# A change to a kernel

A Trainium2 kernel in raw Bass for eight cores. Each change is traced through the code before it is run; then its result is given, and at the end why.

## The inputs

From the reference program:

~~~python
kernel_name = 'mk_decoder_preln_d1_seqx_r4_27d2e2'
~~~

The reference program's inputs, by name, type and shape, before any split over the cores:

~~~text
x: float32 [16, 256, 256]
ctx_1024: float32 [16, 256, 256]
mask_1x1xSxS2_ik0: int32 [1, 1, 256, 256]
L0_attn_Wq: float32 [256, 256]
L0_attn_Wk: float32 [256, 256]
L0_attn_Wv: float32 [256, 256]
L0_xattn_wq: float32 [256, 256]
L0_xattn_wk: float32 [256, 256]
L0_xattn_wv: float32 [256, 256]
L0_xattn_wo: float32 [256, 256]
L0_ffn_w1: float32 [8, 256, 128]
L0_ffn_b1: float32 [8, 128]
L0_ffn_w2: float32 [8, 128, 256]
L0_ffn_b2: float32 [8, 256]
L0_ffn_centroids: float32 [8, 256]
L0_ffn_w_route: float32 [8, 256]
~~~

## The kernel

This version passes the check below. Parts that the changes do not touch are left out, as marked.

~~~python
from contextlib import ExitStack
import concourse.bass as bass
from concourse import mybir
ALU = mybir.AluOpType
ACT = mybir.ActivationFunctionType
AX_X = mybir.AxisListType.X
F32 = mybir.dt.float32
F32R = mybir.dt.float32r
BF16 = mybir.dt.bfloat16
I32 = mybir.dt.int32
NCORES = 8
BATCHES = 16
NB = BATCHES // NCORES
P = 128
S = 256
T = S // P
D = 256
C = D // P
H = 16
DK = D // H
HC = P // DK
E = 8
DE = 128
EPS = 1e-5
MASKED = -float(2 ** 32)
LOWEST = -3.0e38
INV_SQRT_D = 1.0 / 16.0
INV_SQRT_DK = 0.25
NORM_MAX = 1e12
QROWS = 3 * DK
MROWS = QROWS + 1
STACK_AT = (0, P - MROWS)
STACK_END = (P - MROWS, P)
VW = 2 * DK
GROUP = 4
NGROUPS = NB * H // GROUP
NPROBS = 8
GROWS = 96
HEADS = NB * H
LAG = 8
PV_LAG = 2
STEPS = HEADS + LAG + PV_LAG
WARM = {"warm0": 21, "warm1": 2, "warm2": 1, "warm3": 3}
RAMP_WARM = [0, 2, 2, 2, 2, 2, 2, 2, 1, 2, 1, 1]
BEFORE = [("warm0", 0), ("wqk", 0), ("xT", 0), ("selfY", 0), ("warm1", 0), ("selfS", 0), ("selfV", 0), ("selfPT", 0),
          ("xT", 1), ("warm2", 0), ("selfO", 0), ("keys", 0), ("keys", 1), ("selfY", 1), ("alive", 0), ("x2T", 0),
          ("queries", 0), ("second_queries", 0), ("maskT", 0), ("selfS", 1), ("selfV", 1), ("values", 0), ("warm3", 0),
          ("selfPT", 1)]
BEFORE_BANK = {("wqk", 0): 0, ("xT", 0): 1, ("selfY", 0): 2, ("selfS", 0): 3, ("selfV", 0): 4, ("selfPT", 0): 6,
               ("xT", 1): 5, ("selfO", 0): 0, ("keys", 0): 1, ("keys", 1): 2, ("selfY", 1): 3, ("alive", 0): 4,
               ("x2T", 0): 5, ("queries", 0): 0, ("second_queries", 0): 6, ("maskT", 0): 4, ("selfS", 1): 3,
               ("selfV", 1): 5, ("values", 0): 4, ("selfPT", 1): 6}
DURING = {1: [("selfO", 1)], 2: [("values", 1)], 5: [("x2T", 1)], 7: [("queries", 1)],
          27: [("natural0", 0), ("natural1", 0)], 28: [("attT", 0)], 31: [("wo", 0)], 36: [("x3T", 0)],
          37: [("logits", 0)], 39: [("logitsT", 0)]}
MAX_STEP = {GROUP * g + GROUP: g for g in range(NGROUPS)}
PV_STEP = {GROUP * g + GROUP - 1 + LAG + PV_LAG: g for g in range(NGROUPS)}
AHEAD = {40: 1, 41: 1}
AFTER = [("hidden0", 0), ("hidden1", 0), ("natural0", 1), ("natural1", 1), ("hidden2", 0), ("gatesT", 0),
         ("rest2", 0), ("attT", 1), ("gate0", 0), ("gate1", 0), ("hidden3", 0), ("wo", 1), ("rest3", 0),
         ("gate2", 0), ("gate3", 0), ("sum0", 0), ("x3T", 1), ("sum1", 0), ("logits", 1), ("hidden0", 1),
         ("logitsT", 1), ("hidden1", 1), ("sum2", 0), ("hidden2", 1), ("gatesT", 1), ("rest2", 1), ("hidden3", 1),
         ("gate0", 1), ("gate1", 1), ("rest3", 1), ("gate2", 1), ("gate3", 1), ("sum0", 1), ("sum1", 1), ("sum2", 1)]
HALVED = {(f"hidden{name[4]}", b) for name, b in AFTER if name.startswith("rest")}
SUMS = [(e, part) for pair in range(E // 2) for part in range(2) for e in (2 * pair, 2 * pair + 1)]
SUMMED = {"sum0": SUMS[:9], "sum1": SUMS[9:12], "sum2": SUMS[12:]}
FREED = ("gate2", 1)
NBANKS = 7
CROSS_BANKS = (4, 5, 6)
def place_work():
    bank, turn, uses = {}, {}, [0] * NBANKS
    def put(item, k):
        bank[item] = k
        uses[k] += 1
        turn[item] = uses[k]
    for item in BEFORE:
        if item[0] not in WARM:
            put(item, BEFORE_BANK[item])
    before = list(uses)
    n = 0
    for step in range(STEPS):
        if step in MAX_STEP:
            put(("max", MAX_STEP[step]), CROSS_BANKS[n % len(CROSS_BANKS)])
            n += 1
        for item in DURING.get(step, []):
            put(item, CROSS_BANKS[n % len(CROSS_BANKS)])
            n += 1
# ... lines 88 to 97 left out
BANK, TURN, USES_BEFORE = place_work()
SPLIT = ("xT", "selfY", "selfV", "selfPT", "x2T", "attT", "x3T")
FIRST_QUERIES = ("queries", "second_queries")
WV_SELF, WQ, WK, WV, WO = range(5)
PAIRS = [i ^ HC for i in range(32)]
def wait(engine, semaphore, value):
    if value > 0:
        engine.wait_ge(semaphore, value)
def decoder_layer(nc, x, ctxT_in, mask, Wq, Wk, weights, w1, b1, w2, b2, cent, routes,
                  c_ident, c_onehot, c_cos, c_sin, out):
    with ExitStack() as stack:
        def sb(name, shape, dt=F32):
            return stack.enter_context(nc.sbuf_tensor(name, shape, dt))
        def parts(name, shape):
            return sb(name + "_hi", shape, F32R), sb(name + "_lo", shape, F32R)
        def bank(name):
            return stack.enter_context(nc.psum_tensor(name, [P, 2, 256], F32))
        def sem(name):
            return stack.enter_context(nc.semaphore(name))
# ... lines 117 to 119 left out
        work_ps = scores_ps + scoresT_ps + [bank(f"work{k}_ps") for k in range(len(CROSS_BANKS))]
        ident = sb("ident", [P, P])
        ident_b = sb("ident_b", [P, P], BF16)
        cos_k = sb("cos_k", [P, S])
# ... lines 124 to 172 left out
        kstack = sb("kstack", [P, H, S], F32R)
        qstack = sb("qstack", [P, NB, H, S], F32R)
        vals = [sb(f"vals{b}", [P, T, H, VW]) for b in range(NB)]
        maxima = sb("maxima", [P, NB, T, H])
        mrow = sb("mrow", [GROUP, 2, S], F32R)
        probs = sb("probs", [P, NPROBS, T, S])
        att = sb("att", [P, GROUP, S])
        att_rec = sb("att_rec", [P, NB, T, H])
        logits_s = sb("logits_s", [P, NB, S])
# ... lines 182 to 190 left out
        gatesT = [sb(f"gatesT{b}", [GROWS, S], F32R) for b in range(NB)]
        w2s = [qstack[:, 0, 8 * k:8 * k + 8, :] for k in range(2)]
        gated = [[t[:, 8 * k:8 * k + 8, :] for k in range(2)] for t in (kstack[:], qstack[:, 1])]
        hidden = [probs[:, 4 * b:4 * b + 4].rearrange("p a t s -> p (a t) s") for b in range(NB)]
# ... lines 195 to 244 left out
        k_paired, k_mixed, k_summed, k_rounded, k_split = (
            [sem(f"k{b}_{step}") for b in range(NB)] for step in ("paired", "mixed", "summed", "rounded", "split"))
        q_shuffled = sem("q_shuffled")
        q_turned = sem("q_turned")
# ... lines 249 to 254 left out
        k_stacked = [sem(f"k_stacked{b}{c}") for b in range(NB) for c in range(C)]
        q_stacked = [sem(f"q_stacked{b}{c}") for b in range(NB) for c in range(C)]
        scores_ready = sem("scores_ready")
        max_found = sem("max_found")
        mrow_loaded = [sem("mrow_even_loaded"), sem("mrow_odd_loaded")]
        scoresT_ready = sem("scoresT_ready")
        probs_ready = sem("probs_ready")
# ... lines 262 to 275 left out
        def W(name, b):
            return work_ps[BANK[name, b]]
        def begin(pe, name, b):
            wait(pe, work_copied[BANK[name, b]], TURN[name, b] - 1)
        def ready(engine, name, b):
            engine.wait_ge(work_ready[BANK[name, b]], TURN[name, b])
        def copied(engine, name, b):
            engine.wait_ge(work_copied[BANK[name, b]], TURN[name, b])
        def taken(ins, name, b):
            ins.then_inc(work_copied[BANK[name, b]], 1)
        def experts_parts(i):
            return [(t[:, i] if i < 2 else u[:, 4 * (i - 2):4 * (i - 1)]).rearrange("p a b -> p (a b)")
                    for t, u in zip(w1s, w2s)]
        first_mixed = probs[:, 0].rearrange("p t s -> p (t s)")
        def keys_raw(c):
            return rope[c][:, 1].bitcast(F32), rope[c][:, 0].bitcast(F32)
        def queries_parts(b):
            if b == 0:
                places = [probs[:, k].rearrange("p t s -> p (t s)") for k in range(2)]
                return [place.bitcast(F32R) for place in places], (places[1], places[0])
            places = [rope[0][:, k] for k in range(2)]
            return places, (places[1].bitcast(F32), places[0].bitcast(F32))
        block = stack.enter_context(nc.Block())
        @block.sync
        def _(sp):
            outv = out.rearrange("b (t p) d -> p b t d", p=P)
            xv = x.rearrange("b (t p) d -> p b t d", p=P)
            def load_weight(i):
                sp.dma_start(raw_weight[i], weights[i]).then_inc(weight_loaded[i], 16)
            sp.dma_start(xr[:, 0], xv[:, 0]).then_inc(x_loaded[0], 16)
            sp.dma_start(raw_qk[0], Wq.rearrange("(c p) d -> p c d", p=P)).then_inc(raw_loaded[0], 16)
            sp.dma_start(ident[:], c_ident).then_inc(loaded["ident"], 16)
            load_weight(WV_SELF)
            sp.dma_start(xr[:, 1], xv[:, 1]).then_inc(x_loaded[1], 16)
            load_weight(WK)
            for c in range(C):
                sp.dma_start(raw_ctx[:, c], ctxT_in[c]).then_inc(ctx_loaded[c], 16)
            sp.dma_start(raw_mask, mask.rearrange("a b (t p) k -> p (a b t) k", p=P)).then_inc(loaded["mask"], 16)
            sp.dma_start(cos_k[:], c_cos).then_inc(loaded["cos"], 16)
            sp.dma_start(sin_k[:], c_sin).then_inc(loaded["sin"], 16)
            load_weight(WQ)
            load_weight(WV)
            sp.dma_start(cent_s[:], cent).then_inc(loaded["cent"], 16)
            sp.wait_ge(minus_set, 1)
            sp.wait_ge(stacks_zeroed, 1)
            for b in range(NB):
                row = STACK_AT[b] + QROWS
                sp.dma_start(kstack[row:row + 1].bitcast(F32), minus[:].bitcast(F32)).then_inc(loaded["minus"], 16)
            sp.dma_start(raw_routes[:], routes).then_inc(loaded["routes"], 16)
            sp.dma_start(b1T[:], b1).then_inc(loaded["b1"], 16)
            load_weight(WO)
            sp.wait_ge(b2_zeroed, 1)
            for r in range(3):
                sp.dma_start(b2raw[32 * r:32 * r + E], b2).then_inc(b2_loaded, 16)
            def load_experts(i):
                wait(sp, experts_split, i)
                dst = raw_experts[:].rearrange("p (e j) -> p e j", e=E if i < 2 else E // 2)
                src = w1[:, i] if i < 2 else w2[:, 4 * (i - 2):4 * (i - 1)]
                sp.dma_start(dst, src).then_inc(experts_loaded[i], 16)
            load_experts(0)
            sp.dma_start(raw_onehot, c_onehot.rearrange("r (e p) -> r e p", e=E)).then_inc(loaded["onehot"], 16)
            def stack_part(j, b, c, r, src, semaphore):
                rows_ = slice(STACK_AT[b] + r, STACK_AT[b] + QROWS, 3)
                stack_ = kstack[rows_, HC * c:HC * c + HC] if j == 0 else qstack[rows_, b, HC * c:HC * c + HC]
                sp.dma_start(stack_.bitcast(F32), src.bitcast(F32)).then_inc(semaphore, 16)
            def stack_keys(b, c):
                for part, places, made in ((0, (0, 2), k_rounded), (1, (1,), k_split)):
                    sp.wait_ge(made[b], c + 1)
                    for r in places:
                        stack_part(0, b, c, r, rope[c][:, part, b * S:(b + 1) * S], k_stacked[C * b + c])
            def stack_queries(b, c):
                sp.wait_ge(stacks_zeroed, 2 + 2 * b + c)
                for part, places, made in ((0, (0, 1), q_rounded), (1, (2,), q_split)):
                    sp.wait_ge(made, C * b + c + 1)
                    for r in places:
                        stack_part(1, b, c, r, queries_parts(b)[0][part][:, c * S:(c + 1) * S], q_stacked[C * b + c])
            def send_maxima(g):
                b, h = divmod(GROUP * g, H)
                copied(sp, "max", g)
                sp.dma_start(qstack[STACK_AT[b] + QROWS:STACK_AT[b] + MROWS, b, h:h + GROUP].bitcast(F32),
                             mrow[:, g % 2].bitcast(F32)).then_inc(mrow_loaded[g % 2], 16)
            for c in range(C):
                stack_keys(0, c)
                stack_queries(0, c)
            for c in range(C):
                stack_keys(1, c)
            for g in range(NGROUPS):
                send_maxima(g)
                if g in (1, 3):
                    stack_queries(1, g // 2)
                if g in (2, 5, 7):
                    load_experts(1 + (2, 5, 7).index(g))
            for b in range(NB):
                for t in range(T):
                    copied(sp, f"out{t}", b)
                    sp.dma_start(outv[:, b, t], xr[:, b, t]).then_inc(stored, 16)
            sp.wait_ge(stored, 16 * NB * T)
        @block.gpsimd
        def _(pool):
            g = nc.gpsimd
            for t, value in ((half_c, 0.5), (three_c, 3.0), (sixteenth_c, 1.0 / 16.0), (power_c, -0.5),
                             (logit_scale, 1.0)):
                g.memset(t[:], value).then_inc(small_set, 1)
            pool.wait_ge(small_set, 5)
            g.memset(b2raw[:], 0.0).then_inc(b2_zeroed, 1)
            g.memset(minus[:].bitcast(F32), -1.0).then_inc(minus_set, 1)
            g.memset(kstack[:].bitcast(F32), 0.0).then_inc(stacks_zeroed, 1)
            def zero_queries(b, c):
                g.memset(qstack[:, b, HC * c:HC * c + HC].bitcast(F32), 0.0).then_inc(stacks_zeroed, 1)
            def root(l, b):
                n = NB * l + b
                pool.wait_ge(ln_var, n + 1)
                g.tensor_tensor(rs0[:, n, 0:2], var[:, n, 0:2], power_c[:, 0:2], ALU.pow).then_inc(ln_power, 1)
# ... lines 389 to 392 left out
                def then(ins):
                    done[0] += 1
                    ins.then_inc(cosn_ready, 1)
                    pool.wait_ge(cosn_ready, done[0])
# ... lines 397 to 406 left out
            def mask_bits():
                pool.wait_ge(loaded["mask"], 16)
                g.tensor_scalar(maskN[:], raw_mask, 0.0, MASKED, ALU.is_equal, ALU.mult).then_inc(mask_made, 1)
            def low_part(dst, src, hi):
                return g.tensor_tensor(dst, src, hi.bitcast(F32), ALU.subtract)
            def split_weight(i, nth):
                pool.wait_ge(weights_rounded, nth)
                low_part(wT[1][:, i], raw_weight[i], wT[0][:, i]).then_inc(weights_split[i], 1)
            def split_context(c):
                pool.wait_ge(ctx_rounded, c + 1)
                low_part(ctxT[1][:, c], raw_ctx[:, c], ctxT[0][:, c]).then_inc(ctx_split, 1)
            def mix_keys(b, c):
                pool.wait_ge(k_paired[b], c + 1)
                pool.wait_ge(loaded["sin"], 16)
                pairs = keys_raw(c)[1][:, b * S:(b + 1) * S]
                g.tensor_tensor(pairs, pairs, sin_k[:], ALU.mult).then_inc(k_mixed[b], 1)
            def sum_keys(b, c):
                turned, pairs = (t[:, b * S:(b + 1) * S] for t in keys_raw(c))
                pool.wait_ge(k_mixed[b], c + 1)
                if b == 0:
                    pool.wait_ge(k_turned, c + 1)
                else:
                    copied(pool, "keys", c)
                g.tensor_tensor(turned, turned, pairs, ALU.add).then_inc(k_summed[b], 1)
            def split_keys(b, c):
                k = slice(b * S, (b + 1) * S)
                pool.wait_ge(k_rounded[b], c + 1)
                low_part(rope[c][:, 1, k], keys_raw(c)[0][:, k], rope[c][:, 0, k]).then_inc(k_split[b], 1)
            def turn_queries(b):
                (hi, lo), (turned, pairs) = queries_parts(b)
                copied(pool, "alive", 0)
                for c in range(C):
# ... lines 439 to 442 left out
                    if c == C - 1:
                        copied(pool, "queries", b)
                    else:
                        pool.wait_ge(q_turned_first, 1)
                    g.tensor_tensor(turned[:, k], turned[:, k], pairs[:, k], ALU.add).then_inc(q_summed, 1)
                    pool.wait_ge(q_rounded, C * b + c + 1)
                    low_part(lo[:, k], turned[:, k], hi[:, k]).then_inc(q_split, 1)
            def split_experts(i):
                pool.wait_ge(experts_rounded, i + 1)
                hi, lo = experts_parts(i)
                low_part(lo, raw_experts[:], hi).then_inc(experts_split, 1)
            def low_gated(b, i):
                pool.wait_ge(gated_rounded, 4 * b + i + 1)
                k = slice(2 * i, 2 * i + 2)
                low_part(gated[b][1][:, k], hidden[b][:, k], gated[b][0][:, k]).then_inc(gated_split[b][i], 1)
            def centroid_norms():
                v = cent_n[:, 1:2]
                pool.wait_ge(cent_square, 2)
                g.tensor_tensor(cent_n[:, 2:3], v, power_c[0:E, 0:1], ALU.pow).then_inc(cent_newton, 1)
                pool.wait_ge(cent_newton, 1)
                g.tensor_tensor(cent_n[:, 3:4], cent_n[:, 2:3], cent_n[:, 2:3], ALU.mult).then_inc(cent_newton, 1)
                pool.wait_ge(cent_newton, 2)
                g.tensor_tensor(cent_n[:, 4:5], cent_n[:, 3:4], v, ALU.mult).then_inc(cent_newton, 1)
                pool.wait_ge(cent_newton, 3)
                g.tensor_scalar(cent_n[:, 5:6], cent_n[:, 4:5], -0.5, 1.5, ALU.mult, ALU.add).then_inc(cent_newton, 1)
                pool.wait_ge(cent_newton, 4)
                g.tensor_tensor(logit_scale[0:E], cent_n[:, 5:6], cent_n[:, 2:3], ALU.mult).then_inc(cent_newton, 1)
            root(0, 0)
            pool.wait_ge(loaded["ident"], 16)
            g.tensor_copy(ident_b[:], ident[:]).then_inc(ident_rounded, 1)
            pool.wait_ge(xn_ready[0], 1)
            zero_queries(0, 0)
# ... lines 475 to 526 left out
        def _(act):
# ... lines 528 to 530 left out
            def round_weight(i):
                act.wait_ge(weight_loaded[i], 16)
                a.copy(wT[0][:, i], raw_weight[i]).then_inc(weights_rounded, 1)
            def round_context(c):
                act.wait_ge(ctx_loaded[c], 16)
                a.copy(ctxT[0][:, c], raw_ctx[:, c]).then_inc(ctx_rounded, 1)
            def round_experts(i):
                act.wait_ge(experts_loaded[i], 16)
                a.copy(experts_parts(i)[0], raw_experts[:]).then_inc(experts_rounded, 1)
            def round_out(name, b):
                ready(act, name, b)
                hi, lo = parts_of[name][b]
                a.copy(hi[:], W(name, b)[:]).then_inc(rounded[name], 1)
            def round_keys(b, c):
                k = slice(b * S, (b + 1) * S)
                act.wait_ge(k_summed[b], c + 1)
                a.copy(rope[c][:, 0, k], keys_raw(c)[0][:, k]).then_inc(k_rounded[b], 1)
            def centre(l, b):
                n = NB * l + b
                act.wait_ge(ln_var, n + 1)
                for t in range(T):
                    last = a.activation(rows[b][:, t], xr[:, b, t], ACT.Identity, bias=neg_mean[:, n, t:t + 1])
                last.then_inc(ln_centred, 1)
            def scale_rows(l, b):
                n = NB * l + b
                act.wait_ge(ln_centred, l + 1)
                act.wait_ge(ln_newton, 3 * n + 3)
                for t in range(T):
                    last = a.activation(rows[b][:, t], rows[b][:, t], ACT.Copy, scale=rstd[:, n, t:t + 1])
                last.then_inc(xn_ready[b], 1)
            def round_queries(b, c):
                act.wait_ge(q_summed, C * b + c + 1)
                k = slice(c * S, (c + 1) * S)
                (hi, lo), (turned, pairs) = queries_parts(b)
                a.copy(hi[:, k], W(FIRST_QUERIES[c], 0)[:, 0] if b == 0 else turned[:, k]).then_inc(q_rounded, 1)
            def copy_values(b):
                ready(act, "values", b)
                act.wait_ge(vals_set, b + 1)
                taken(a.copy(vals[b][:, :, :, 0:DK], W("values", b)[:].rearrange("p t (h d) -> p t h d", h=H)),
                      "values", b)
            def spread_alive():
                act.wait_ge(mask_made, 2)
                for t in range(T):
                    a.activation(alive_b[:, t], dead[:, t:t + 1].to_broadcast([P, P]), ACT.Copy, bias=1.0,
                                 scale=1.0 / MASKED).then_inc(alive_spread, 1)
            def make_mask():
                act.wait_ge(mask_made, 2)
                for t in range(T):
                    a.activation(maskN[:, t], maskN[:, t], ACT.Identity, bias=dead[:, t:t + 1]).then_inc(
                        mask_ready, 1)
            def copy_mask():
                ready(act, "maskT", 0)
                taken(a.copy(maskT[:], W("maskT", 0)[:]), "maskT", 0)
            def self_softmax(b):
                act.wait_ge(self_bias_ready, b + 1)
                for t in range(T):
                    last = a.activation(rows[b][:, t], W("selfS", b)[:, t], ACT.Exp, bias=self_bias[:, b, t:t + 1],
                                        accum_out=self_sum[:, b, t:t + 1])
                taken(last, "selfS", b)
            def softmax(i):
                act.wait_ge(scoresT_ready, i + 1)
                if i == 0:
                    for w in weights_split:
                        act.wait_ge(w, 1)
                wait(act, pv_done, (i - NPROBS) // GROUP + 1)
                a.activation(probs[:, i % NPROBS], scoresT_ps[i % 2][:], ACT.Exp, scale=INV_SQRT_DK).then_inc(
                    probs_ready, 1)
            def round_maxima(g):
                ready(act, "max", g)
                wait(act, mrow_loaded[g % 2], 16 * (g // 2))
                taken(a.copy(mrow[:, g % 2], W("max", g)[0:GROUP, 0, :]), "max", g)
            def copy_attention(k):
                act.wait_ge(pv_done, 2 * k + 2)
                half = k % 2
                if half == 0 and k:
                    copied(act, "natural1", 0)
                a.copy(att[:, 2 * half:2 * half + 2, :], pv_ps[:]).then_inc(att_copied, 1)
            def scaled_logits(b):
                ready(act, "logits", b)
                act.wait_ge(vals_set, 4)
                act.wait_ge(cent_newton, 5)
                taken(a.activation(logits_s[0:2 * E, b], W("logits", b)[0:2 * E, 0, :], ACT.Copy,
                                   scale=logit_scale[:]), "logits", b)
            def gate_exponentials(b):
                act.wait_ge(gate_shift, b + 1)
                a.activation(expd[:, b], shifted[:, b], ACT.Exp).then_inc(gate_exp, 1)
            def gates_out(b):
                ready(act, "gatesT", b)
                a.copy(gatesT[b][:], W("gatesT", b)[0:GROWS, 0, :]).then_inc(gatesT_rounded, 1)
            def expert_rows(b, i):
                name = f"hidden{i}"
                ready(act, name, b)
                for k in range(2):
                    e = 2 * i + k
                    last = a.activation(hidden[b][:, e], W(name, b)[:, k], ACT.Gelu, bias=b1T[:, e:e + 1])
                taken(last, name, b)
            def round_gated(b, i):
                copied(act, f"gate{i}", b)
                a.copy(gated[b][0][:, 2 * i:2 * i + 2], hidden[b][:, 2 * i:2 * i + 2]).then_inc(gated_rounded, 1)
            act.wait_ge(work_ready[BANK["wqk", 0]], TURN["wqk", 0])
            a.activation(wqk[0][:], W("wqk", 0)[:], ACT.Copy, scale=INV_SQRT_D).then_inc(wqk_rounded, 1)
# ... lines 632 to 660 left out
            round_weight(WO)
            act.wait_ge(loaded["routes"], 16)
            a.copy(cwT[0][:], raw_routes[:]).then_inc(routes_rounded, 1)
            def round_constants():
                act.wait_ge(b2_loaded, 48)
                a.copy(b2s[:], b2raw[:]).then_inc(b2_rounded, 1)
                act.wait_ge(loaded["b1"], 16)
                act.wait_ge(loaded["onehot"], 16)
                a.copy(onehot[:], raw_onehot).then_inc(onehot_rounded, 1)
            round_constants()
            centre(1, 1)
            during = {2: [lambda: copy_values(1)], 3: [lambda: scale_rows(1, 1)], 5: [lambda: round_out("x2T", 1)],
                      6: [lambda: round_experts(0)],
                      8: [lambda: round_queries(1, 0)], 11: [lambda: round_queries(1, 1)],
                      20: [lambda: round_experts(1)], 28: [lambda: round_out("attT", 0)],
                      36: [lambda: round_out("x3T", 0)], 37: [lambda: scaled_logits(0)],
                      41: [lambda: gate_exponentials(0)], 42: [lambda: a.preload_act_table(ACT.Gelu)]}
            for step in range(STEPS + 1):
                for k in range(NGROUPS // 2):
                    if PV_STEP.get(step - 1) == 2 * k + 1:
                        copy_attention(k)
                if 0 <= step - LAG < HEADS:
                    softmax(step - LAG)
                if step in MAX_STEP:
                    round_maxima(MAX_STEP[step])
                for action in during.get(step, []):
                    action()
            act.wait_ge(pv_done, NGROUPS)
            expert_rows(0, 0)
            gates_out(0)
            expert_rows(0, 1)
            round_out("attT", 1)
            round_gated(0, 0)
            expert_rows(0, 2)
            round_gated(0, 1)
            expert_rows(0, 3)
            a.preload_act_table(ACT.Exp)
            round_gated(0, 2)
            round_out("x3T", 1)
            round_gated(0, 3)
            scaled_logits(1)
            gate_exponentials(1)
            a.preload_act_table(ACT.Gelu)
            expert_rows(1, 0)
# ... lines 705 to 713 left out
        def _(dve):
            v = nc.vector
            def carry(i):
                v.memset(carrier[:, i:i + 1], 0.0)
            def moments(l, b):
# ... lines 719 to 721 left out
                elif l == 1:
                    copied(dve, "selfO", b)
                else:
                    copied(dve, "wo", b)
                carry(0)
# ... lines 727 to 735 left out
                if l == 2:
                    v.tensor_scalar(var[:, n, 2:4], mv[:, n, 0:2, 1], 1e-37, None, ALU.max)
                if l < 2 and b == 1:
                    v.tensor_scalar(neg_mean[:, n, 0:2], mv[:, n, 0:2, 0], -1.0, None, ALU.mult)
# ... lines 740 to 762 left out
            def split_out(name, b):
                dve.wait_ge(rounded[name], b + 1)
                hi, lo = parts_of[name][b]
                taken(v.tensor_tensor(lo[:], W(name, b)[:], hi[:].bitcast(F32), ALU.subtract), name, b)
            def find_alive():
                dve.wait_ge(mask_made, 1)
                v.tensor_reduce(dead[:], maskN[:], AX_X, ALU.max, negate=True).then_inc(mask_made, 1)
            def turned_masks():
                ready(dve, "alive", 0)
                dve.wait_ge(loaded["cos"], 16)
                dve.wait_ge(loaded["sin"], 16)
                v.tensor_tensor(cos_q[:], cos_k[:], W("alive", 0)[:, 0, :], ALU.mult)
                taken(v.tensor_tensor(sin_q[:], sin_k[:], W("alive", 0)[:, 0, :], ALU.mult), "alive", 0)
            def self_maximum(b):
                ready(dve, "selfS", b)
                v.tensor_reduce(self_bias[:, b], W("selfS", b)[:], AX_X, ALU.max, negate=True).then_inc(
                    self_bias_ready, 1)
            def add_self_attention(b):
                copied(dve, "selfS", b)
                v.reciprocal(self_rec[:, b], self_sum[:, b]).then_inc(self_rec_ready, 1)
                dve.wait_ge(self_rec_ready, b + 1)
                ready(dve, "selfO", b)
                for t in range(T):
                    last = v.scalar_tensor_tensor(xr[:, b, t], W("selfO", b)[:, t], self_rec[:, b, t:t + 1],
                                                  xr[:, b, t], ALU.mult, ALU.add)
                taken(last, "selfO", b)
            def turn_keys(b, c):
                k = slice(b * S, (b + 1) * S)
                turned, pairs = (t[:, k] for t in keys_raw(c))
                ready(dve, "keys", c)
                dve.wait_ge(loaded["cos"], 16)
                v.stream_shuffle(pairs, W("keys", c)[:, b], PAIRS).then_inc(k_paired[b], 1)
                ins = v.tensor_tensor(turned, W("keys", c)[:, b], cos_k[:], ALU.mult)
                if b == 0:
                    ins.then_inc(k_turned, 1)
                else:
                    taken(ins, "keys", c)
            def pair_first_queries(c):
                ready(dve, FIRST_QUERIES[c], 0)
                ps = W(FIRST_QUERIES[c], 0)
                v.stream_shuffle(ps[:, 1], ps[:, 0], PAIRS).then_inc(q_shuffled, 1)
            def turn_first_queries(c):
                dve.wait_ge(q_shuffled, c + 1)
                ps = W(FIRST_QUERIES[c], 0)
                v.tensor_tensor(ps[:, 0], ps[:, 0], cos_q[:], ALU.mult).then_inc(q_turned, 1)
            def mix_first_queries(c):
                dve.wait_ge(q_shuffled, c + 1)
                ps = W(FIRST_QUERIES[c], 0)
                v.tensor_tensor(first_mixed[:, c * S:(c + 1) * S], ps[:, 1], sin_q[:], ALU.mult).then_inc(q_mixed, 1)
            def sum_first_queries(c):
                dve.wait_ge(q_turned, c + 1)
                dve.wait_ge(q_mixed, c + 1)
                ps = W(FIRST_QUERIES[c], 0)
                v.tensor_tensor(ps[:, 0], ps[:, 0], first_mixed[:, c * S:(c + 1) * S], ALU.add).then_inc(q_summed, 1)
            def split_first_queries(c):
                dve.wait_ge(q_rounded, c + 1)
                k = slice(c * S, (c + 1) * S)
                hi, lo = queries_parts(0)[0]
                ps = W(FIRST_QUERIES[c], 0)
                v.tensor_tensor(lo[:, k], ps[:, 0], hi[:, k].bitcast(F32), ALU.subtract).then_inc(q_split, 1)
                dve.wait_ge(q_split, c + 1)
                taken(v.memset(carrier[:, 6 + c:7 + c], 0.0), FIRST_QUERIES[c], 0)
# ... lines 825 to 838 left out
            def head_max(i):
                b, h = divmod(i, H)
                dve.wait_ge(scores_ready, i + 1)
                if i == 0:
                    dve.wait_ge(mask_ready, T)
                carry(2 + i % 2)
                for t in range(T):
                    ps = scores_ps[i % 2][:, t]
                    last = v.tensor_tensor_reduce(ps, ps, maskN[:, t], 1.0, LOWEST, ALU.add, ALU.max,
                                                  maxima[:, b, t, h:h + 1])
                last.then_inc(max_found, 1)
            def normalise_attention(b, t):
                name = f"natural{t}"
                ready(dve, name, b)
                heads = W(name, b)[:].rearrange("p a (g w) -> p (a g) w", w=VW)
                v.reciprocal(att_rec[:, b, t], heads[:, :, DK]).then_inc(att_rec_ready, 1)
                dve.wait_ge(att_rec_ready, T * b + t + 1)
                taken(v.tensor_tensor(rows[b][:, t].rearrange("p (h d) -> p h d", h=H), heads[:, :, 0:DK],
                                      att_rec[:, b, t].unsqueeze(2).to_broadcast([P, H, DK]), ALU.mult), name, b)
            def add_attention(b):
                ready(dve, "wo", b)
                taken(v.tensor_tensor(xr[:, b], xr[:, b], W("wo", b)[:], ALU.add), "wo", b)
# ... lines 861 to 895 left out
            def gates_low_part(b):
                dve.wait_ge(gatesT_rounded, b + 1)
                taken(v.tensor_tensor(gatesT[b][32:32 + E], W("gatesT", b)[32:32 + E, 0, :],
                                      gatesT[b][32:32 + E].bitcast(F32), ALU.subtract), "gatesT", b)
            def apply_gate(b, i):
                name = f"gate{i}"
                copied(dve, f"hidden{i}", b)
                ready(dve, name, b)
                k = slice(2 * i, 2 * i + 2)
                taken(v.tensor_tensor(hidden[b][:, k], hidden[b][:, k], W(name, b)[:], ALU.mult), name, b)
            def round_experts(i):
                dve.wait_ge(experts_loaded[i], 16)
                v.tensor_copy(experts_parts(i)[0], raw_experts[:]).then_inc(experts_rounded, 1)
            def low_gated(b, i):
                dve.wait_ge(gated_rounded, 4 * b + i + 1)
                k = slice(2 * i, 2 * i + 2)
                v.tensor_tensor(gated[b][1][:, k], hidden[b][:, k], gated[b][0][:, k].bitcast(F32),
                                ALU.subtract).then_inc(gated_split[b][i], 1)
            def add_experts(b, t):
                name = f"out{t}"
                ready(dve, name, b)
                taken(v.tensor_tensor(xr[:, b, t], xr[:, b, t], W(name, b)[:, 0], ALU.add), name, b)
# ... lines 918 to 954 left out
            def centroid_squares():
                dve.wait_ge(loaded["cent"], 16)
                carry(5)
                v.tensor_tensor_reduce(cent_sq[:], cent_s[:], cent_s[:], 1.0, 0.0, ALU.mult, ALU.add,
                                       cent_n[:, 0:1]).then_inc(cent_square, 1)
                dve.wait_ge(cent_square, 1)
                v.tensor_scalar(cent_n[:, 1:2], cent_n[:, 0:1], 1e-24, None, ALU.max).then_inc(cent_square, 1)
            during = {1: [lambda: add_self_attention(1)], 2: [lambda: moments(1, 1)], 3: [lambda: normalise(1, 1)],
                      5: [lambda: split_out("x2T", 1)], 7: [lambda: pair_queries(1)], 18: [centroid_squares],
# ... lines 964 to 1001 left out
        def _(pe):
            t_ = nc.tensor
            def transposed(dst, src):
                for c in range(C):
                    for t in range(T):
                        last = t_.transpose(dst[:, c, t * P:(t + 1) * P], src[:, t, c * P:(c + 1) * P], ident[:])
                return last
            def accumulate(dst, factors):
                terms = []
                for left, right in factors:
                    terms += [(left[0], right[0]), (left[0], right[1]), (left[1], right[0])]
                for i, (left, right) in enumerate(terms):
                    last = t_.matmul(dst, left, right, start=i == 0, stop=i == len(terms) - 1)
                return last
            def product(dst, left, right, late=1, low_ready=None, other_ready=None):
                other, low = ((0, 1), (1, 0)) if late == 0 else ((1, 0), (0, 1))
                for ready_, (l, r) in ((None, (0, 0)), (other_ready, other), (low_ready, low)):
                    if ready_:
                        ready_()
                    for m in range(2):
                        for c in range(C):
                            last = t_.matmul(dst[:, m], left[l][:, c, m * P:(m + 1) * P], right[r][:, c, :],
                                             start=(l, r, m, c) == (0, 0, 0, 0),
                                             stop=(l, r) == low and m == 1 and c == C - 1)
                return last
            def first_queries():
# ... lines 1028 to 1031 left out
                for l, r in ((0, 0), (1, 0), (0, 1)):
                    if r == 1:
                        copied(pe, "x2T", 0)
                    for m, name in enumerate(FIRST_QUERIES):
                        for c in range(C):
                            last = t_.matmul(W(name, 0)[:, 0], wq[l][:, c, m * P:(m + 1) * P], x2T[0][r][:, c, :],
                                             start=(l, r, c) == (0, 0, 0), stop=r == 1 and c == C - 1)
                        if r == 1:
                            last.then_inc(work_ready[BANK[name, 0]], 1)
            def weight(i):
                pe.wait_ge(weights_split[i], 1)
                return [t[:, i] for t in wT]
            def of_batch(b):
                return [t[:, :, b * S:(b + 1) * S] for t in ctxT]
            def make_wqk(ps):
                for w in raw_loaded:
                    pe.wait_ge(w, 16)
                for m in range(2):
                    for c in range(C):
                        last = t_.matmul(ps[:, m], raw_qk[0][:, c, m * P:(m + 1) * P], raw_qk[1][:, c, :],
                                         start=c == 0, stop=c == C - 1)
                return last
            def keep_warm(n):
                for _ in range(n):
                    t_.matmul(pv_ps[:].rearrange("p a b -> p (a b)"), nc.const_aps.tensor(1.0, [P, P], BF16),
                              nc.const_aps.tensor(1.0, [P, 2 * S], BF16), start=True, stop=True)
            def work(name, b, halves=(0, 1)):
# ... lines 1059 to 1063 left out
                elif name in ("xT", "x2T", "x3T"):
                    pe.wait_ge(xn_ready[b], ("xT", "x2T", "x3T").index(name) + 1)
                    pe.wait_ge(loaded["ident"], 16)
                    last = transposed(ps, rows[b])
                elif name == "selfY":
# ... lines 1069 to 1084 left out
                    pe.wait_ge(ctx_split, C)
                    wk = weight(WK)
                    last = accumulate(ps[:].rearrange("p b t -> p (b t)"),
                                      [([w[:, c, b * P:(b + 1) * P] for w in wk], [x_[:, c, :] for x_ in ctxT])
                                       for c in range(C)])
                elif name == "values":
                    last = product(ps, of_batch(b), weight(WV))
                elif (name, b) == ("queries", 0):
                    first_queries()
                    return
                elif name == "queries":
                    pe.wait_ge(rounded["x2T"], b + 1)
                    last = product(ps, weight(WQ), x2T[b], 1, lambda: copied(pe, "x2T", b))
                elif name == "alive":
                    pe.wait_ge(alive_spread, T)
                    for t in range(T):
                        last = t_.matmul(ps[:, 0, t * P:(t + 1) * P], alive_b[:, t], ident[:], start=True, stop=True)
                elif name == "maskT":
                    pe.wait_ge(mask_ready, T)
                    last = transposed(ps, maskN[:])
                elif name == "max":
                    pe.wait_ge(max_found, GROUP * b + GROUP)
                    batch, h = divmod(GROUP * b, H)
                    for t in range(T):
                        last = t_.transpose(ps[0:GROUP, 0, t * P:(t + 1) * P], maxima[:, batch, t, h:h + GROUP], ident[:])
                elif name.startswith("natural"):
                    t = int(name[7])
                    pe.wait_ge(att_copied, 2 * b + 2)
                    flat = ps[:].rearrange("p a b -> p (a b)")
                    for g in range(GROUP):
                        last = t_.transpose(flat[:, g * P:(g + 1) * P], att[:, g, t * P:(t + 1) * P], ident[:])
                elif name == "attT":
                    for t in range(T):
                        copied(pe, f"natural{t}", b)
                    last = transposed(ps, rows[b])
                elif name == "wo":
                    pe.wait_ge(rounded["attT"], b + 1)
                    last = product(ps, attT[b], weight(WO), 0, lambda: copied(pe, "attT", b))
                elif name == "logits":
                    pe.wait_ge(rounded["x3T"], b + 1)
                    pe.wait_ge(routes_split, 1)
                    for w, x_ in ((0, 0), (1, 0), (0, 1)):
                        if x_:
                            copied(pe, "x3T", b)
                        for c in range(C):
                            last = t_.matmul(ps[0:2 * E, 0, :], cwT[w][:, c, :], x3T[b][x_][:, c, :],
                                             start=(w, x_, c) == (0, 0, 0), stop=x_ == 1 and c == C - 1)
                elif name == "logitsT":
                    copied(pe, "logits", b)
                    for t in range(T):
                        last = t_.transpose(ps[:, 0, t * P:(t + 1) * P], logits_s[:, b, t * P:(t + 1) * P], ident[:])
                elif name == "gatesT":
                    pe.wait_ge(gates_ready, b + 1)
                    for t in range(T):
                        last = t_.transpose(ps[0:GROWS, 0, t * P:(t + 1) * P], gates[:, b, t, :], ident[:])
                elif name.startswith("hidden"):
                    i = int(name[6])
# ... lines 1142 to 1146 left out
                elif name.startswith("gate"):
# ... lines 1148 to 1150 left out
                    for k in range(2):
                        last = t_.matmul(ps[:, k], onehot[:, 2 * i + k, :], gatesT[b][:], start=True, stop=True)
                if halves[-1] == 1:
                    last.then_inc(work_ready[BANK[name, b]], 1)
            def sum_experts(b, products):
                if products[0] == SUMS[0]:
# ... lines 1157 to 1161 left out
                    for t in range(T):
                        t_.matmul(W(f"out{t}", b)[:, 0], gatesT[b][:, t * P:(t + 1) * P], b2s[:], start=True, stop=False)
                pieces = [(e, part, t) for e, part in products for t in range(T)]
                if b == NB - 1 and products[-1] == SUMS[-1]:
                    pieces.sort(key=lambda piece: piece[2])
                for e, part, t in pieces:
                    if e % 2 == 0 and t == 0:
                        if part == 0:
                            pe.wait_ge(gated_rounded, 4 * b + e // 2 + 1)
                        else:
                            pe.wait_ge(gated_split[b][e // 2], 1)
                    for w in w2s[:2 - part]:
                        last = t_.matmul(W(f"out{t}", b)[:, 0], gated[b][part][:, e, t * P:(t + 1) * P], w[:, e, :],
                                         start=False, stop=(e, part) == SUMS[-1])
                    if (e, part) == SUMS[-1]:
                        last.then_inc(work_ready[BANK[f"out{t}", b]], 1)
            def scores(i):
                b, h = divmod(i, H)
                if h % HC == 0:
                    pe.wait_ge(k_stacked[C * b + h // HC], 48)
                    pe.wait_ge(q_stacked[C * b + h // HC], 48)
                if i < 2:
                    wait(pe, work_copied[i], USES_BEFORE[i])
                wait(pe, max_found, i - 1)
                for t in range(T):
                    last = t_.matmul(scores_ps[i % 2][:, t], qstack[0:STACK_END[b], b, h, t * P:(t + 1) * P],
                                     kstack[0:STACK_END[b], h, :],
                                     start=True, stop=True)
                last.then_inc(scores_ready, 1)
            def scoresT(i):
                b, h = divmod(i, H)
                g = i // GROUP
                if i % GROUP == 0:
                    pe.wait_ge(mrow_loaded[g % 2], 16 * (g // 2 + 1))
                if i == 0:
                    pe.wait_ge(loaded["minus"], 16 * NB)
                    copied(pe, "maskT", 0)
                    pe.wait_ge(ident_rounded, 1)
                if i < 2:
                    wait(pe, work_copied[2 + i], USES_BEFORE[2 + i])
                wait(pe, probs_ready, i - 1)
                for t in range(T):
                    t_.matmul(scoresT_ps[i % 2][:, t], kstack[0:STACK_END[b], h, t * P:(t + 1) * P],
                              qstack[0:STACK_END[b], b, h, :],
                              start=True, stop=False)
                    last = t_.matmul(scoresT_ps[i % 2][:, t], ident_b[:], maskT[:, t], start=False, stop=True)
                last.then_inc(scoresT_ready, 1)
            def attend(g):
                b, h0 = divmod(GROUP * g, H)
                pe.wait_ge(probs_ready, GROUP * g + GROUP)
                if g % 2 == 0:
                    wait(pe, att_copied, g // 2)
                if g % (H // GROUP) == 0:
                    copied(pe, "values", b)
                for t in range(T):
                    for j in range(GROUP):
                        last = t_.matmul(pv_ps[VW * j:VW * j + VW, g % 2], vals[b][:, t, h0 + j, :],
                                         probs[:, (GROUP * g + j) % NPROBS, t], start=t == 0, stop=t == T - 1)
                last.then_inc(pv_done, 1)
            for name, b in BEFORE:
                if name in WARM:
                    keep_warm(WARM[name])
                elif name == "second_queries":
                    continue
                else:
                    work(name, b)
            for step in range(STEPS):
                if step < HEADS:
                    scores(step)
                if step < len(RAMP_WARM):
                    keep_warm(RAMP_WARM[step])
                if 0 <= step - LAG < HEADS:
                    scoresT(step - LAG)
                if step in MAX_STEP:
                    work("max", MAX_STEP[step])
                if step in PV_STEP:
                    attend(PV_STEP[step])
                for name, b in DURING.get(step, []):
                    work(name, b)
                for k in range(AHEAD.get(step, 0)):
                    work(*AFTER[sum(n for s_, n in AHEAD.items() if s_ < step) + k])
            for name, b in AFTER[sum(AHEAD.values()):]:
                if name.startswith("sum"):
                    sum_experts(b, SUMMED[name])
                elif name.startswith("rest"):
                    work(f"hidden{name[4]}", b, (1,))
                elif (name, b) in HALVED:
                    work(name, b, (0,))
                else:
                    work(name, b)
def shape_constants():
    import numpy as np
    ident = np.eye(P, dtype=np.float32)
    onehot = np.zeros((GROWS, E, P), np.float32)
    for e in range(E):
# ... lines 1257 to 1262 left out
    sin = np.repeat(np.sin(angle).astype(np.float32) * sign, HC, axis=0)
    return {"c_ident": ident, "c_onehot": onehot.reshape(GROWS, E * P), "c_cos": cos, "c_sin": sin}
def kernel(x, ctx_1024, mask_1x1xSxS2_ik0, L0_attn_Wq, L0_attn_Wk, L0_attn_Wv, L0_xattn_wq, L0_xattn_wk, L0_xattn_wv,
           L0_xattn_wo, L0_ffn_w1, L0_ffn_b1, L0_ffn_w2, L0_ffn_b2, L0_ffn_centroids, L0_ffn_w_route):
# ... lines 1267 to 1270 left out
    def turned(w):
        return np.asarray(w).T.reshape(C, P, -1).transpose(1, 0, 2)
    def dims_first(w):
        return np.asarray(w).reshape(C, HC, DK, D).transpose(0, 2, 1, 3).reshape(D, D)
# ... lines 1275 to 1287 left out
    }
    whole = {name: np.ascontiguousarray(a) for name, a in whole.items()}
    per_core = []
    for core in range(NCORES):
# ... lines 1292 to 1298 left out
    args = [nc.dram_tensor(f"in_{name}", per_core[0][name].shape, _mybir.dt.from_np(per_core[0][name].dtype),
                           kind="ExternalInput").ap() for name in names]
    args.append(nc.dram_tensor("out_dram", (NB, S, D), F32, kind="ExternalOutput").ap())
# ... lines 1302 to 1306 left out
~~~

## The check

Each version is built for the chip and then run in the instruction-level simulator with its race detector on. The run must end, and the outputs must be finite and agree with the reference within bounds. A version can fail by a data race, a semaphore race, a deadlock, NaN or inf, wrong values, a read of memory that it has not written, or a refusal by the build. The simulator fills memory that was never written with NaN and refuses most reads of bytes that still belong to an earlier tile.

## Change 1, to the kernel above

~~~diff
--- before.py
+++ after.py
@@ -38,8 +38,12 @@
 GROWS = 96
 HEADS = NB * H
 LAG = 8
+PAIR_LAG = 6
 PV_LAG = 2
 STEPS = HEADS + LAG + PV_LAG
+MAX_GROUPS = [(0, 2), (2, 2), (4, 2), (6, 2)] + [(h, GROUP) for h in range(8, HEADS, GROUP)]
+MAX_GROUP_OF = {h: g for g, (h, n) in enumerate(MAX_GROUPS)}
+SCOREST_STEP = {h + (PAIR_LAG if h < 8 else LAG): h for h in range(HEADS)}
 WARM = {"warm0": 21, "warm1": 2, "warm2": 1, "warm3": 3}
 RAMP_WARM = [0, 2, 2, 2, 2, 2, 2, 2, 1, 2, 1, 1]
 BEFORE = [("warm0", 0), ("wqk", 0), ("xT", 0), ("selfY", 0), ("warm1", 0), ("selfS", 0), ("selfV", 0), ("selfPT", 0),
@@ -53,8 +57,8 @@
 DURING = {1: [("selfO", 1)], 2: [("values", 1)], 5: [("x2T", 1)], 7: [("queries", 1)],
           27: [("natural0", 0), ("natural1", 0)], 28: [("attT", 0)], 31: [("wo", 0)], 36: [("x3T", 0)],
           37: [("logits", 0)], 39: [("logitsT", 0)]}
-MAX_STEP = {GROUP * g + GROUP: g for g in range(NGROUPS)}
-PV_STEP = {GROUP * g + GROUP - 1 + LAG + PV_LAG: g for g in range(NGROUPS)}
+MAX_STEP = {h + n: g for g, (h, n) in enumerate(MAX_GROUPS)}
+PV_STEP = {step + PV_LAG: h // GROUP for step, h in SCOREST_STEP.items() if h % GROUP == GROUP - 1}
 AHEAD = {40: 1, 41: 1}
 AFTER = [("hidden0", 0), ("hidden1", 0), ("natural0", 1), ("natural1", 1), ("hidden2", 0), ("gatesT", 0),
          ("rest2", 0), ("attT", 1), ("gate0", 0), ("gate1", 0), ("hidden3", 0), ("wo", 1), ("rest3", 0),
@@ -350,21 +354,22 @@
                     for r in places:
                         stack_part(1, b, c, r, queries_parts(b)[0][part][:, c * S:(c + 1) * S], q_stacked[C * b + c])
             def send_maxima(g):
-                b, h = divmod(GROUP * g, H)
+                i, n = MAX_GROUPS[g]
+                b, h = divmod(i, H)
                 copied(sp, "max", g)
-                sp.dma_start(qstack[STACK_AT[b] + QROWS:STACK_AT[b] + MROWS, b, h:h + GROUP].bitcast(F32),
-                             mrow[:, g % 2].bitcast(F32)).then_inc(mrow_loaded[g % 2], 16)
+                sp.dma_start(qstack[STACK_AT[b] + QROWS:STACK_AT[b] + MROWS, b, h:h + n].bitcast(F32),
+                             mrow[0:n, g % 2].bitcast(F32)).then_inc(mrow_loaded[g % 2], 16)
             for c in range(C):
                 stack_keys(0, c)
                 stack_queries(0, c)
             for c in range(C):
                 stack_keys(1, c)
-            for g in range(NGROUPS):
+            for g, (h, n) in enumerate(MAX_GROUPS):
                 send_maxima(g)
-                if g in (1, 3):
-                    stack_queries(1, g // 2)
-                if g in (2, 5, 7):
-                    load_experts(1 + (2, 5, 7).index(g))
+                if h + n in (8, 16):
+                    stack_queries(1, (h + n) // 8 - 1)
+                if h + n in (12, 24, 32):
+                    load_experts(1 + (12, 24, 32).index(h + n))
             for b in range(NB):
                 for t in range(T):
                     copied(sp, f"out{t}", b)
@@ -592,13 +597,16 @@
                 if i == 0:
                     for w in weights_split:
                         act.wait_ge(w, 1)
+                    for c in range(C):
+                        act.wait_ge(q_stacked[c], 48)
                 wait(act, pv_done, (i - NPROBS) // GROUP + 1)
                 a.activation(probs[:, i % NPROBS], scoresT_ps[i % 2][:], ACT.Exp, scale=INV_SQRT_DK).then_inc(
                     probs_ready, 1)
             def round_maxima(g):
                 ready(act, "max", g)
                 wait(act, mrow_loaded[g % 2], 16 * (g // 2))
-                taken(a.copy(mrow[:, g % 2], W("max", g)[0:GROUP, 0, :]), "max", g)
+                n = MAX_GROUPS[g][1]
+                taken(a.copy(mrow[0:n, g % 2], W("max", g)[0:n, 0, :]), "max", g)
             def copy_attention(k):
                 act.wait_ge(pv_done, 2 * k + 2)
                 half = k % 2
@@ -679,8 +687,8 @@
                 for k in range(NGROUPS // 2):
                     if PV_STEP.get(step - 1) == 2 * k + 1:
                         copy_attention(k)
-                if 0 <= step - LAG < HEADS:
-                    softmax(step - LAG)
+                if step in SCOREST_STEP:
+                    softmax(SCOREST_STEP[step])
                 if step in MAX_STEP:
                     round_maxima(MAX_STEP[step])
                 for action in during.get(step, []):
@@ -1103,10 +1111,11 @@
                     pe.wait_ge(mask_ready, T)
                     last = transposed(ps, maskN[:])
                 elif name == "max":
-                    pe.wait_ge(max_found, GROUP * b + GROUP)
-                    batch, h = divmod(GROUP * b, H)
+                    i, n = MAX_GROUPS[b]
+                    pe.wait_ge(max_found, i + n)
+                    batch, h = divmod(i, H)
                     for t in range(T):
-                        last = t_.transpose(ps[0:GROUP, 0, t * P:(t + 1) * P], maxima[:, batch, t, h:h + GROUP], ident[:])
+                        last = t_.transpose(ps[0:n, 0, t * P:(t + 1) * P], maxima[:, batch, t, h:h + n], ident[:])
                 elif name.startswith("natural"):
                     t = int(name[7])
                     pe.wait_ge(att_copied, 2 * b + 2)
@@ -1190,8 +1199,8 @@
                 last.then_inc(scores_ready, 1)
             def scoresT(i):
                 b, h = divmod(i, H)
-                g = i // GROUP
-                if i % GROUP == 0:
+                if i in MAX_GROUP_OF:
+                    g = MAX_GROUP_OF[i]
                     pe.wait_ge(mrow_loaded[g % 2], 16 * (g // 2 + 1))
                 if i == 0:
                     pe.wait_ge(loaded["minus"], 16 * NB)
@@ -1230,8 +1239,8 @@
                     scores(step)
                 if step < len(RAMP_WARM):
                     keep_warm(RAMP_WARM[step])
-                if 0 <= step - LAG < HEADS:
-                    scoresT(step - LAG)
+                if step in SCOREST_STEP:
+                    scoresT(SCOREST_STEP[step])
                 if step in MAX_STEP:
                     work("max", MAX_STEP[step])
                 if step in PV_STEP:
~~~

### Trace

1. Hunks in diff order.
 - Constants: `PAIR_LAG`, `MAX_GROUPS`, `MAX_GROUP_OF`, `SCOREST_STEP` are added.
 - `MAX_STEP` and `PV_STEP` are rebuilt. They feed `place_work`, so the turns of banks 4 to 6 move.
 - SP: `send_maxima` writes n heads of `qstack`'s maximum row from `mrow[0:n]`. The triggers for `stack_queries(1, c)` and `load_experts` are now keyed by `h + n`.
 - ACT: `softmax(0)` also waits on `q_stacked[0]` and `q_stacked[1]`. `round_maxima` copies n rows. `softmax` follows `SCOREST_STEP`.
 - PE: "max" transposes n columns. `scoresT` waits on `mrow_loaded` by `MAX_GROUP_OF` and is called by `SCOREST_STEP`.

2. Tables by hand. The groups are (0,2), (2,2), (4,2), (6,2), (8,4), (12,4) … (28,4), ten in all. `MAX_STEP` = 2:0, 4:1, 6:2, 8:3, 12:4, 16:5, 20:6, 24:7, 28:8, 32:9. `SCOREST_STEP` puts heads 0–7 at steps 6–13 and heads 8–31 at 16–39. Keys do not collide, and steps 14 and 15 are empty. `PV_STEP` = 11:0, 15:1, 21:2, 25:3, 29:4, 33:5, 37:6, 41:7. `STEPS` is still 42, so the last attend runs at step 41.

3. Does any head use its maximum before it is loaded? `scoresT(0)` at step 6 waits `mrow_loaded[0]` ≥ 16 (group 0, made at step 2). `scoresT(2)` at 8 waits `mrow_loaded[1]` ≥ 16, `scoresT(4)` at 10 waits [0] ≥ 32, and `scoresT(6)` at 12 waits [1] ≥ 32. `scoresT(8)` at 16 waits [0] ≥ 48 (group 4), and `scoresT(28)` waits group 9, [1] ≥ 80. Odd heads share the wait of their group. The counts match one 16 per DMA.

4. Can `mrow` be overwritten under its DMA, or a count be met by a different DMA? `wait(act, mrow_loaded[g % 2], 16 * (g // 2))` gives 16 for g = 2, 32 for g = 4 and 64 for g = 9. Thus the earlier DMA of that parity is complete before the copy. SP's `copied(sp, "max", g)` follows that copy. Two DMAs never share one semaphore in flight, the hazard the Trainium skill's DMA page warns of.

5. Shapes. The transpose takes `maxima[:, batch, t, h:h + n]`, [128, 2], to `ps[0:2, 0, …]`. ACT copies two partitions from PSUM partition 0. The DMA moves 2×256 elements from `mrow[0:2]` to one row of two heads. All start at partition 0 or at the row used before, and no group crosses a batch.

6. Does the early maximum row disturb `scores`? `scores` reads row 48 for batch 0 and needs it zero. Group 0 writes heads 0 and 1 only. The transpose waited `max_found` ≥ 2, which follows `scores_ready` for both heads, so no later `scores` reads those cells. `stack_part` stops at `STACK_AT[b] + QROWS`, so it misses that row.

7. Does `softmax` now overwrite live data in `probs`? `queries_parts(0)` lives in `probs[:, 0]` and `probs[:, 1]`, and `stack_queries(0, 1)` reads it by DMA. Formerly `scores(8)`, with its wait `q_stacked[C * b + h // HC], 48`, preceded `scoresT(0)` on PE. Now `scoresT(0)` runs at step 6 and only `scores(0)`'s wait on chunk 0 precedes it. The added `act.wait_ge(q_stacked[c], 48)` for both c restores it: each chunk has three DMAs, 3×16 = 48. `first_mixed` and the low parts are finished before those DMAs through `q_summed`, `q_rounded` and `q_split`. The `weights_split` waits remain for weights. Other aliases of `probs` sit in left-out lines.

8. Slot reuse: `softmax(8)` at step 16 waits `pv_done` ≥ 1 from `attend(0)` at step 11. `softmax(12)` at 20 waits 2 from step 15, and `softmax(31)` waits 6 from step 33, ahead of ACT step 39. `attend(1)` needs `probs_ready` 8, given by `softmax(7)` at 13.

9. `pv_ps` is also written by `keep_warm`. Could a warm matmul land on `attend(0)`, now two steps earlier? `RAMP_WARM` has 12 entries, the last at step 11. In step 11 the order is `scores`, `keep_warm`, `scoresT`, `attend(0)`. The Trainium skill's TensorE page has matmuls starting and completing in program order, so the warm write is before. At step 15 no warm remains. `copy_attention(0)` runs at ACT step 16 after `pv_done` ≥ 2, and `attend(2)` at 21 waits `att_copied` ≥ 1. The margin is a single position in the loop, but it holds.

10. Banks: `selfO`1→4, max0→5, `values`1→6, max1→4, `x2T`1→5, max2→6, `queries`1→4, max3→5, max4→6, max5→4, max6→5, max7→6, natural→4, 5, max8→6, `attT`→4, `wo`→5, max9→6, `x3T`→4, logits→5, `logitsT`→6. PE's order in a step, max before `DURING`, agrees with `place_work`. Prior users are all emptied by earlier steps: max1 waits `selfO`1 (DVE step 1), max2 waits `values`1 (ACT step 2), max3 waits `x2T`1 (DVE step 5). From natural on, the sequence is the old one rotated. The placement of `AFTER` is left out.

11. Deadlock at ACT step 6: the order is `softmax(0)`, `round_maxima(2)`, `round_experts(0)`. `softmax(0)` needs PE step 6, which needs `max_found` ≥ 5 for `scores(6)` and group 0's DMA. Group 0 was copied at ACT step 2, and SP reaches it after `stack_keys(1, c)`, whose work is not in ACT's `during`. PE can still run `queries` 1 at step 7, since `scoresT(1)` waits `probs_ready` 0. `weights_split` comes from Pool. A Pool wait on `experts_rounded` before the last weight split would close a cycle. That order is left out, and nothing printed shows it.

12. SP blocks in `stack_queries(1, 0)` after g = 3, until ACT step 8's `round_queries(1, 0)` and Pool's split. ACT step 8 first runs `softmax(2)`, needing group 1 (already sent), then `round_maxima(3)`. Group 4, behind that block, is needed only at PE step 16. `scoresT(6)` at 12 needs group 3, sent before the block. After g = 5 (16), `stack_queries(1, 1)` needs ACT step 11, done by then. `load_experts` 1, 2, 3 follow g = 4, 7, 9, after the same heads as before.

13. Weighing: no fault follows from the printed lines. The riskiest new access is `softmax(0)` writing `probs[:, 0]` while `stack_queries(0, 1)` may still read it, closed by `act.wait_ge(q_stacked[c], 48)`. Next is `attend(0)` beside the last warm matmul, closed by order within step 11. What remains is Pool's order and the left-out `AFTER` placement. The forecast is a pass.

Verdict before the run: it passes the check (chance of passing: 85 in 100).

### Result

The version passed the check. It also gave the right result on a Trainium2 chip.

## Why change 1 passed

A near version failed with a data race:

~~~text
RaceCondition: Single-core race (core 0)
WRITE(probs) without proper synchronization with prior op READ(probs) that updates q_stacked01 to 32, but this WRITE only waited on q_stacked01 >= 0. The prior op is SDMA packets on HWDGE queue of SP (qSPDynamicHW) engines 0,1,2,3,4,5,6,7,8,9,10,11,12,13,14,15 (#34 on engine 0).
Prior Instruction I-98 :  SP DMACopy out=[dt.float32@qstack_set+10240:[[24576, 16], [256, 8], [1, 256]]] in=[dt.float32@probs_set+256:[[4096, 128], [1, 1], [1, 256]]] queue=qSPDynamicHW mode=Copy oob_is_err=True cce_op=AluOpType.bypass single_packet=False ant_dge_precooked=False  update:S[q_stacked01]+=16
[cut]
~~~

From that version to this one:

~~~diff
--- before.py
+++ after.py
@@ -598,4 +598,6 @@
                     for w in weights_split:
                         act.wait_ge(w, 1)
+                    for c in range(C):
+                        act.wait_ge(q_stacked[c], 48)
                 wait(act, pv_done, (i - NPROBS) // GROUP + 1)
                 a.activation(probs[:, i % NPROBS], scoresT_ps[i % 2][:], ACT.Exp, scale=INV_SQRT_DK).then_inc(
~~~

The place where it could most easily have broken is `softmax(0)`, the first softmax write into `probs[:, 0]`. For batch 0, `queries_parts(b)` keeps the high query parts there, and `stack_queries(0, 1)` reads columns 256 to 511 by DMA.

With `LAG = 8`, `scores(8)` came before `scoresT(0)` in step 8, and its wait `q_stacked[C * b + h // HC], 48` (chunk 1, since HC is 8) covered those reads through PE. Now `scoresT(0)` runs in step 6, after `scores(0)` to `scores(6)`, which wait on chunk 0 only. The added `act.wait_ge(q_stacked[c], 48)` for both chunks closes this: three DMAs of 16 each make 48.

The near version lacks just these two lines. Its message names a `probs` write that waited on `q_stacked01 >= 0`, and DMA I-98 reading `probs_set+256`, chunk 1's high half. The writing instruction is cut off, but the printed code leaves `softmax(0)`: the two lines that repair the race stand only in front of its activation, and the next softmax into that slot, `softmax(8)`, already follows `scores(8)` and its wait for chunk 1.

That SP issued I-98 before group 0's maxima is not enough: a later packet's write comes after an earlier packet's read only within one ring, I-98 is spread over engines 0 to 15 while group 0's maxima, read from two partitions, use at most two engines, and the Trainium skill's DMA page says completion is not FIFO per issuing engine. The wait adds no cycle on SP, because `stack_queries(0, 1)` is issued before `send_maxima(0)`, which `scoresT(0)` needs anyway. The near version on a chip: not run.

The trace in hindsight. The forecast was right, and step 7 decided it: it found the lost `scores(8)` protection and the line that replaces it, which the near version's message confirms. The printed part of `place_work` reads `MAX_STEP` and not the `PV_STEP` that step 1 also names. Recounted: ten groups, `PV_STEP` from 11 to 41, `mrow_loaded` counts up to 80, `pv_done` 6 for `softmax(31)`, and banks 4 to 6 in step 10 all agree with the code. Step 10 left the placement of `AFTER` open and step 11 left Pool's order open, both on left-out lines. The passing run settles these for the simulator: no deadlock and no race was reported. The chip gave the right result too.

To carry over. When a schedule change starts a consumer on a compute engine earlier, list the waits of the instructions that used to run before it on its own queue and before its producers on theirs, and check that each buffer it overwrites, aliases included, still has each DMA reader's full semaphore count waited for.
